# A change to a kernel

A Trainium2 kernel in raw Bass. Each change is traced through the code before it is run; then its result is given, and at the end why.

## The inputs

The reference program's inputs, by name, type and shape:

~~~text
x: float32 [8, 128, 128]
ctx_1024: float32 [8, 77, 128]
mask_1x1xSxS2_bk1: bool [1, 1, 128, 77]
L0_attn_ln_gamma: float32 [128]
L0_attn_ln_beta: float32 [128]
L0_attn_w_qkv: float32 [128, 384]
L0_attn_b_qkv: float32 [384]
L0_attn_w_out: float32 [128, 128]
L0_attn_b_out: float32 [128]
L0_xattn_Wq: float32 [128, 128]
L0_xattn_Wkv: float32 [128, 256]
L0_xattn_Wp: float32 [128, 128]
L0_xattn_bp: float32 [128]
L0_xattn_ln_g: float32 [8]
L0_xattn_ln_b: float32 [8]
L0_ffn_gate_w: float32 [8, 128]
L0_ffn_down_w: float32 [8, 64, 128]
L0_ffn_down_b: float32 [8, 64]
L0_ffn_up_w: float32 [8, 128, 64]
L0_ffn_up_b: float32 [8, 128]
L1_attn_ln_w: float32 [128]
L1_attn_ln_b: float32 [128]
L1_attn_r_w1: float32 [128, 64]
L1_attn_r_b1: float32 [64]
L1_attn_r_w2: float32 [64, 1]
L1_attn_r_b2: float32 [1]
L1_attn_Wq: float32 [128, 128]
L1_attn_bq: float32 [128]
L1_attn_Wk: float32 [128, 128]
L1_attn_bk: float32 [128]
L1_attn_Wv: float32 [128, 128]
L1_attn_bv: float32 [128]
L1_attn_Wo: float32 [128, 128]
L1_attn_bo: float32 [128]
L1_attn_in_w: float32 [128, 512]
L1_attn_conv_w: float32 [256, 4]
L1_attn_conv_b: float32 [256]
L1_attn_xproj_w: float32 [256, 40]
L1_attn_dt_w: float32 [8, 256]
L1_attn_dt_b: float32 [256]
L1_attn_A_log: float32 [256, 16]
L1_attn_Dp: float32 [256]
L1_attn_out_w: float32 [256, 128]
L1_xattn_W_q: float32 [128, 128]
L1_xattn_W_k: float32 [128, 128]
L1_xattn_W_v: float32 [128, 128]
L1_xattn_W_o: float32 [128, 128]
L1_ffn_gate_w: float32 [128, 8]
L1_ffn_Wg: float32 [8, 128, 256]
L1_ffn_Wu: float32 [8, 128, 256]
L1_ffn_Wd: float32 [8, 256, 128]
~~~

## The kernel

This version passes the check below. Parts that the changes do not touch are left out, as marked.

~~~python
from contextlib import ExitStack
import math
import numpy as np
import concourse.bass as bass
from concourse import mybir
F32 = mybir.dt.float32
BF16 = mybir.dt.bfloat16
U8 = mybir.dt.uint8
ALU = mybir.AluOpType
ACT = mybir.ActivationFunctionType
AX = mybir.AxisListType
B, T, D = 8, 128, 128
H, HD = 16, 8
G = 4
J = H // G
NU = B * G
NC = 77
VW = 32
HB = B // 2
E0, BN = 8, 64
KSEL = T // 4
TS = T - KSEL
DC, DS, DTR = 4, 16, 8
DIN = 2 * D
NH = DIN // 128
E1, IW = 8, 256
NI = IW // 128
EPS = 1e-5
MASKED = -1e30
class Ring:
    def __init__(self, banks, full, copied, jobs):
        self.banks, self.full, self.copied, self.jobs = banks, full, copied, jobs
        self.index = {name: n for n, name in enumerate(jobs)}
        self.filled = self.emptied = 0
    def fill(self, pe, name):
        n, size = self.filled, len(self.banks)
        assert self.jobs[n] == name, (self.jobs[n], name)
        if n >= size:
            pe.wait_ge(self.copied, n - size + 1)
        self.filled += 1
        return self.banks[n % size]
    def take(self, reader, name):
        n = self.emptied
        assert self.jobs[n] == name, (self.jobs[n], name)
        reader.wait_ge(self.full, n + 1)
        self.emptied += 1
        return self.banks[n % len(self.banks)]
    def wait_copied(self, eng, *names):
        eng.wait_ge(self.copied, max(self.index[n] for n in names) + 1)
    def drain(self, pe):
        if self.filled:
            pe.wait_ge(self.copied, self.filled)
class Count:
    def __init__(self, sem):
        self.sem, self.n = sem, 0
    def then(self, ins):
        ins.then_inc(self.sem, 1)
        self.n += 1
        return self.n
class Attention:
    def __init__(self, sem, name, nk, scale, kM, V, Wo, XB, Xout, masked=False):
        self.nk, self.scale, self.kM, self.V = nk, scale, kM, V
        self.Wo, self.XB, self.Xout, self.masked = Wo, XB, Xout, masked
# ... lines 64 to 70 left out
        self.pv_done = sem(f"{name}_pv_done")
        self.outT_copied = sem(f"{name}_outT_copied")
        self.out_ready = sem(f"{name}_out_ready")
        self.recip_ready = sem(f"{name}_recip_ready")
        self.normed = sem(f"{name}_normed")
        self.normedT_ready = sem(f"{name}_normedT_ready")
        self.normedT_copied = sem(f"{name}_normedT_copied")
        self.proj_ready = sem(f"{name}_proj_ready")
        self.residual_ready = sem(f"{name}_residual_ready")
# ... lines 80 to 85 left out
ACT_JOBS = (["x0T.0", "q1.0", "k1.0", "x0T.1", "q1.1", "k1.1", "ctxT.0", "ctxT.1", "W5T", "down3T", "up3T",
# ... lines 87 to 93 left out
DVE_JOBS = (["v1.0", "v1.1", "kv.0", "kv.1", "kv.2", "kv.3", "v5.0", "v5.1", "q2.0", "q2.1"]
            + ["logits8", "cT", "cexp", "up.0", "up.1"]
            + ["cumU", "va", "BC.0", "BC.1", "dposA.0", "dposA.1", "dposS.0", "dposS.1", "dl.0", "dl.1", "logits6"])
def build(nc, a, out):
    ctx = ExitStack()
    with ctx:
        _build(nc, ctx, a, out)
def _build(nc, ctx, a, out):
    def sb(name, shape, dt=F32):
        return ctx.enter_context(nc.sbuf_tensor(name, shape, dt))
    def sem(name):
        return ctx.enter_context(nc.semaphore(name))
    PS = ctx.enter_context(nc.psum_tensor("PS", [128, 8, 512], F32))
    ident = sb("ident", [128, 128])
    identb = sb("identb", [128, 128], BF16)
    before = sb("before", [128, 128])
    after = sb("after", [128, 128])
# ... lines 111 to 117 left out
    earlier = sb("earlier", [8, 8, 8])
# ... lines 119 to 137 left out
    rw1 = sb("rw1", [128, D // 2]); rb1 = sb("rb1", [D // 2, 1]); rw2 = sb("rw2", [D // 2, 1]); rb2 = sb("rb2", [128, 1])
    Wqkvo4 = sb("Wqkvo4", [128, 4, D]); bqk4 = sb("bqk4", [128, 2]); bv4 = sb("bv4", [128, D])
    posbias = sb("posbias", [128, D])
    inw4 = sb("inw4", [128, 2 * DIN]); convw = sb("convw", [128, DIN, DC]); convb = sb("convb", [128, NH])
    convin = sb("convin", [128, DC, DIN])
    xproj = sb("xproj", [128, NH, DTR + 2 * DS]); dtw = sb("dtw", [DTR, DIN]); dtb = sb("dtb", [128, NH])
    Alog = sb("Alog", [128, NH, DS]); Aneg = sb("Aneg", [128, NH, DS]); Dp = sb("Dp", [128, NH])
    outw4 = sb("outw4", [128, NH, D]); diagD = sb("diagD", [128, NH, 128])
    gate6 = sb("gate6", [128, E1])
    Wgu = [sb(f"Wgu{i}", [128, 2, IW]) for i in range(2)]
    Wd6 = [sb(f"Wd6_{i}", [128, NI, D]) for i in range(2)]
    X = [sb(f"X{i}", [128, B, D]) for i in range(2)]
    XH = sb("XH", [128, B, D])
    XB = sb("XB", [128, B, D])
    xT = sb("xT", [128, B, T])
    ctxT = sb("ctxT", [128, B, NC])
    qT = sb("qT", [128, B, T])
    qG = sb("qG", [128, 2, G, T])
    big = sb("big", [128, J * B * T + B * H * VW])
    kM1 = big[:, 0:J * B * T].rearrange("p (j b t) -> p j b t", j=J, b=B)
    V1 = big[:, J * B * T:].rearrange("p (b h w) -> p b h w", b=B, h=H)
    kM2 = sb("kM2", [128, J, B, NC]); V2full = sb("V2", [128, B * H * VW]); V2 = V2full[0:NC].rearrange("p (b h w) -> p b h w", b=B, h=H)
    kM5 = sb("kM5", [128, J, B, NC]); V5 = sb("V5", [NC, B, H, VW])
    mb1 = sb("mb1", [128, J]); sc2 = sb("sc2", [128, J]); sh2 = sb("sh2", [128, J]); mb4 = sb("mb4", [128, J])
    qc = sb("qc", [128, B, D]); sq = sb("sq", [128, B, D])
    hss = sb("hss", [128, B * H]); hvar = sb("hvar", [128, B * H]); hr0 = sb("hr0", [128, B * H]); hr1 = sb("hr1", [128, B * H])
    wmean = sb("wmean", [128, 2, H])
    Eb = sb("Eb", [128, 3, J, 128]); PT = sb("PT", [128, 3, J, 128]); mx = sb("mx", [128, 3, J])
    outT = sb("outT", [128, G, 128]); rs = sb("rs", [128, 2, H]); oN = sb("oN", [128, 2, D]); oNT = sb("oNT", [128, 2, D])
    R = sb("R", [128, B, D]); st = sb("st", [128, B, 6]); mv = sb("mv", [128, B, 2]); ve = sb("ve", [128, B]); rstd = sb("rstd", [128, B])
    ld = {k: sem(f"loaded_{k}") for k in ("x0", "x1", "a1", "ctx", "l2", "l5", "l3", "l4", "ssm", "g6", "bc4")}
    expert_loaded = [sem("expert_loaded0"), sem("expert_loaded1")]
    stored = sem("stored")
    const_ready = sem("const_ready")
    aring = Ring([0, 1, 2, 3], sem("act_bank_full"), sem("act_bank_copied"), ACT_JOBS)
    dring = Ring([4, 5, 6, 7], sem("dve_bank_full"), sem("dve_bank_copied"), DVE_JOBS)
    dve_step, act_step, pool_step = Count(sem("dve_step")), Count(sem("act_step")), Count(sem("pool_step"))
    ln_var, ln_rstd = sem("ln_var"), sem("ln_rstd")
    ev = {}
    def event(name):
        if name not in ev:
            ev[name] = sem(name)
        return ev[name]
    at1 = Attention(sem, "at1", T, 1 / math.sqrt(HD), kM1, V1, Wo1[:], XB, X[1])
    at2 = Attention(sem, "at2", NC, math.sqrt(HD), kM2, V2, Wp2[:], XB, X[0])
    at5 = Attention(sem, "at5", NC, 1 / math.sqrt(HD), kM5, V5, W5T[:, 3, :], X[0], X[1], masked=True)
    def bank4(i, p=128):
        return PS[0:p, i, :].rearrange("p (b t) -> p b t", b=4)
    x_src = a["x"].rearrange("b t d -> t b d")
    def col(ap):
        return ap.rearrange("(p o) -> p o", o=1)
    def row(ap, p=128):
        return ap.rearrange("(o n) -> o n", o=1).to_broadcast([p, ap.shape[0]])
# ... lines 191 to 227 left out
    def loaded(eng, *keys):
        for k in keys:
            eng.wait_ge(ld[k], need[k])
    def load(eng, *keys):
        for k in keys:
            for dst, src in loads[k]:
                eng.dma_start(dst, src, allow_slow_non_contiguous=True).then_inc(ld[k], 16)
    W768 = B * TS
    du = untransposed[:].rearrange("p (h n) -> p h n", h=NH)
# ... lines 237 to 239 left out
    def spare(t):
        return t[:].rearrange("p b d -> p (b d)")[:, 0:W768]
# ... lines 242 to 245 left out
    NDA, NDB, NHS, NHC = len(dA), len(dBu), len(hst), len(hC)
# ... lines 247 to 253 left out
    PADT = DC - 1 + T
# ... lines 255 to 269 left out
    BC, BC3 = Ebflat[:, 0:W768], Ebflat[:, W768:].bitcast(BF16)[:, 0:W768]
    BCh, BCm = sqb[:, 0:W768], sqb[:, W768:2 * W768]
    dpos = qc
    hid = big[:, 0:4 * B * T].rearrange("p (t n) -> p t n", t=4)
    pooledT = sb("pooledT", [128, B])
    g8 = sb("g8", [8, 8]); m8 = sb("m8", [8, 1]); c8 = sb("c8", [8, 8]); t64 = sb("t64", [8, 8, 8]); e64 = sb("e64", [8, 8, 8])
    r8 = sb("r8", [8, 8]); cT = sb("cT", [8, 8]); cexp = sb("cexp", [128, 4, B])
    aff = sb("aff", [128, B, E1]); am = sb("am", [128, B])
    hidE = [big[:, i * NI * B * T:(i + 1) * NI * B * T].rearrange("p (i n) -> p i n", i=NI) for i in range(2)]
    silu6 = [kM2flat[:, i * 512:(i + 1) * 512] for i in range(4)]
    block = ctx.enter_context(nc.Block())
    @block.sync
    def _(sp):
        load(sp, "x0", "x1", "a1", "l2", "l5", "l4", "g6")
        for e in range(E1):
            if e >= 2:
                sp.wait_ge(event("down_ready"), 2 * (e - 1))
            src = a["L1_ffn_Wg"][e], a["L1_ffn_Wu"][e]
            for i in range(2):
                sp.dma_start(Wgu[e % 2][:, i, :], src[i]).then_inc(expert_loaded[e % 2], 16)
            sp.dma_start(Wd6[e % 2][:], a["L1_ffn_Wd"][e].rearrange("(i p) d -> p i d", p=128))\
                .then_inc(expert_loaded[e % 2], 16)
        for c in range(2):
            sp.wait_ge(event("out_ready"), c + 1)
            sp.dma_start(out.rearrange("b t d -> t b d")[:, c * HB:(c + 1) * HB, :],
                         X[0][:, c * HB:(c + 1) * HB, :]).then_inc(stored, 16)
        sp.wait_ge(stored, 32)
    @block.gpsimd
    def _(pool):
        load(pool, "ctx", "l3", "ssm", "bc4")
        P_ = nc.gpsimd
        def step(ins):
            pool.wait_ge(pool_step.sem, pool_step.then(ins))
        def affine(t, op, pattern, multiplier=1):
            return P_.affine_select(out=t, in_=t, compare_op=op, fill=1.0, base=0, pattern=pattern,
                                    channel_multiplier=multiplier)
# ... lines 306 to 333 left out
        def rstds():
            for c in range(2):
                pool.wait_ge(ln_var, powers.n + 1)
                h = slice(c * HB, (c + 1) * HB)
                powers.then(P_.tensor_tensor(out=rstd[:, h], in0=ve[:, h], in1=neg_half[:], op=ALU.pow))
        def attention_pool(at, query_jobs):
            def queries(b):
                aring.wait_copied(pool, query_jobs[b // HB])
                if b >= 2:
                    pool.wait_ge(at.scores_ready, G * (b - 1))
                P_.tensor_tensor(out=qG[:, b % 2], in0=qT[:, b, :].rearrange("p (o t) -> p o t", o=1).to_broadcast([128, G, T]),
                                 in1=groupmask[:].rearrange("p (g o) -> p g o", o=1).to_broadcast([128, G, T]), op=ALU.mult)\
                    .then_inc(at.queries_ready, 1)
# ... lines 347 to 355 left out
        def wide(bias):
            return bias[:].rearrange("p (o n) -> p o n", o=1).to_broadcast([128, B, D])
# ... lines 358 to 394 left out
    def _(act):
        A_ = nc.scalar.activation
        def step(ins):
            act.wait_ge(act_step.sem, act_step.then(ins))
        def copy_out(name, dst, view, func=ACT.Identity, **kw):
            A_(dst, view(aring.take(act, name)), func, **kw).then_inc(aring.copied, 1)
        def masked(name, dst, view, scale, shift):
            i = aring.take(act, name)
            for j in range(J):
                ins = A_(dst(j), view(i), ACT.Identity, scale=scale[:, j:j + 1],
                         **({"bias": shift[:, j:j + 1]} if shift is not None else {}))
            ins.then_inc(aring.copied, 1)
        def bank_full(i):
            return PS[:, i, :]
        def bank_ctx(i):
            return PS[:, i, 0:HB * NC].rearrange("p (b n) -> p b n", b=HB)
        def half(t, c):
            return t[:, c * HB:(c + 1) * HB, :]
        def attention_scalar(at):
            nk = at.nk
            for s in range(NU + 12):
                if s < NU:
                    act.wait_ge(at.shifted, s + 1)
                    A_(Eb[:, s % 3, :, 0:nk], Eb[:, s % 3, :, 0:nk], ACT.Exp, scale=at.scale).then_inc(at.exp_ready, 1)
                if 1 <= s <= NU:
                    u = s - 1
                    act.wait_ge(at.probsT_ready, u + 1)
                    if u >= 3:
                        act.wait_ge(at.pv_done, u - 2)
                    A_(PT[0:nk, u % 3, :, :], bank4(3 + u % 2, nk), ACT.Copy).then_inc(at.probsT_copied, 1)
                if s >= 5 and (s - 5) % G == 0 and (s - 5) // G < B:
                    b = (s - 5) // G
                    act.wait_ge(at.pv_done, G * b + G)
                    if b:
                        act.wait_ge(at.out_ready, b)
                    A_(outT[:], bank4(5), ACT.Copy).then_inc(at.outT_copied, 1)
                if s >= 8 and (s - 8) % G == 0 and (s - 8) // G < B:
                    b = (s - 8) // G
                    act.wait_ge(at.normedT_ready, b + 1)
                    if b >= 2:
                        act.wait_ge(at.proj_ready, b - 1)
                    A_(oNT[:, b % 2, :], PS[:, 7, 0:128], ACT.Copy).then_inc(at.normedT_copied, 1)
        def head_rstd(rows, ready, name):
            act.wait_ge(event(ready), 1)
            step(A_(hr0[0:rows], hss[0:rows], ACT.Ln, scale=1.0 / HD, bias=eps_col[0:rows]))
            A_(hr0[0:rows], hr0[0:rows], ACT.Exp, scale=-0.5).then_inc(event(name), 1)
        act.wait_ge(const_ready, 1)
        loaded(act, "a1")
        act.wait_ge(event("small1"), 1)
        for c in range(2):
            copy_out(f"x0T.{c}", half(xT, c), bank4, scale=gamma1[:], bias=beta1[:])
# ... lines 446 to 455 left out
        head_rstd(NC, "k_ss", "k_rstd")
        act.wait_ge(event("small2"), 1)
        for c in range(2):
            masked(f"k2.{c}", lambda j: kM2[:, j, c * HB:(c + 1) * HB, :], bank_ctx, sc2, sh2)
# ... lines 460 to 466 left out
        for c in range(2):
            copy_out(f"x2T.{c}", half(xT, c), bank4)
        dring.wait_copied(act, "logits8")
        A_(g8[:], g8[:], ACT.Exp).then_inc(event("gate3_exp"), 1)
        for c in range(2):
            for t in range(4):
# ... lines 473 to 490 left out
        copy_out("qa", qTa, lambda i: PS[:, i, 0:B * KSEL].rearrange("p (b k) -> p b k", b=B), bias=bqk4[:, 0:1])
        act.wait_ge(event("small4"), 1)
        masked("ka", lambda j: kMa[:, j, :, :], lambda i: PS[:, i, 0:B * KSEL].rearrange("p (b k) -> p b k", b=B),
                    headmask, mb4)
        for c in range(2):
            copy_out(f"dt.{c}", dtp[:, c * W384:(c + 1) * W384], lambda i: PS[0:DTR, i, 0:W384])
        for h in range(NH):
            for c in range(2):
                i = aring.take(act, f"delta.{h}.{c}")
                w = slice(c * W384, (c + 1) * W384)
                A_(sp_abs[:, h, w], PS[:, i, 0:W384], ACT.Abs, bias=dtb[:, h:h + 1])
                A_(sp_relu[:, h, w], PS[:, i, 0:W384], ACT.Relu, bias=dtb[:, h:h + 1]).then_inc(aring.copied, 1)
        act.wait_ge(aring.copied, aring.emptied)
        step(A_(sp_exp, sp_abs, ACT.Exp, scale=-1.0))
        A_(sp_log, sp_exp, ACT.Ln, bias=1.0).then_inc(event("softplus_parts"), 1)
        loaded(act, "ssm")
        A_(Aneg[:], Alog[:], ACT.Exp).then_inc(event("a_exp"), 1)
        act.wait_ge(event("pa_shifted"), 1)
        A_(Pa, Pa, ACT.Exp, scale=1 / math.sqrt(HD)).then_inc(event("pa_exp"), 1)
        copy_out("oaT", oaT, lambda i: PS[:, i, 0:256].rearrange("p (b t) -> p b t", b=2))
        def decay(n):
            s, h = n // NH, n % NH
            if n >= NDA:
                act.wait_ge(event("h_ready"), n - NDA + 1)
            A_(dA[n % NDA].rearrange("p (b t) -> p b t", b=B)[:, :, 1:TS],
               delta[:, h, :].rearrange("p (b t) -> p b t", b=B)[:, :, 1:TS],
               ACT.Exp, scale=Aneg[:, h, s:s + 1]).then_inc(event("dA_ready"), 1)
        act.wait_ge(event("delta_ready"), 1)
        for s in range(DS):
            act.wait_ge(event("bc_ready"), s + 1)
            if s >= 2:
                act.wait_ge(event("dBu_ready"), NH * (s - 1))
            A_(Bsb[s % 2].rearrange("p (c n) -> p c n", c=2), PS[:, 4:6, 0:W384], ACT.Copy)\
                .then_inc(event("b_copied"), 1)
            if s >= 2:
                act.wait_ge(event("hC_ready"), NH * (s - 1))
            A_(Csb[s % 2].rearrange("p (c n) -> p c n", c=2), PS[:, 6:8, 0:W384], ACT.Copy)\
                .then_inc(event("c_copied"), 1)
# ... lines 529 to 535 left out
        for c in range(2):
            copy_out(f"x5T.{c}", half(xT, c), bank4)
        dring.wait_copied(act, "logits6")
        A_(aff[:], aff[:], ACT.Exp).then_inc(event("aff_exp"), 1)
        for k in range(E1 * NI * 2):
            act.wait_ge(event("gate_ready"), k + 1)
            if k >= 4:
                act.wait_ge(event("hidden_ready"), k - 3)
            A_(silu6[k % 4], PS[:, k % 2, :], ACT.Silu).then_inc(event("silu_ready"), 1)
    @block.vector
    def _(dve):
        V_ = nc.vector
        def step(ins):
            dve.wait_ge(dve_step.sem, dve_step.then(ins))
        def take(name):
            return dring.take(dve, name)
        def bank_full(i, p=128, n=512):
            return PS[0:p, i, 0:n]
        def half(t, c):
            return t[:, c * HB:(c + 1) * HB, :]
        var_sent = Count(ln_var)
        def norm_halves(src, dst, done, halves=(0, 1)):
            for c in halves:
                for b in range(c * HB, (c + 1) * HB):
# ... lines 560 to 565 left out
            for c in halves:
                dve.wait_ge(ln_rstd, var_sent.n - len(halves) + halves.index(c) + 1)
                for b in range(c * HB, (c + 1) * HB):
                    ins = V_.tensor_scalar(dst[:, b, :], src[:, b, :], mv[:, b, 0:1], rstd[:, b:b + 1],
                                           ALU.subtract, ALU.mult)
                ins.then_inc(event(done), 1)
        def centre(W, k):
            w = W.rearrange("p (h d) -> p h d", h=H)
            step(V_.tensor_reduce(wmean[:, k, :], w, axis=AX.X, op=ALU.add))
            step(V_.tensor_scalar(wmean[:, k, :], wmean[:, k, :], 1.0 / HD, None, ALU.mult))
            return V_.tensor_tensor(w, w, wmean[:, k, :].rearrange("p (h o) -> p h o", o=1).to_broadcast([128, H, HD]),
                                    ALU.subtract)
# ... lines 578 to 587 left out
            step(V_.tensor_tensor(hr1[0:rows], hr1[0:rows], hr0[0:rows], ALU.mult))
            V_.tensor_tensor(sq[0:rows].rearrange("p b (h d) -> p (b h) d", d=HD),
                             qc[0:rows].rearrange("p b (h d) -> p (b h) d", d=HD),
                             hr1[0:rows].rearrange("p (n o) -> p n o", o=1).to_broadcast([rows, B * H, HD]),
                             ALU.mult).then_inc(event(done), 1)
        def attention_vector(at):
            nk = at.nk
            def scores(u):
                return PS[:, u % 3, 0:J * nk].rearrange("p (j k) -> p j k", j=J)
            for s in range(-1, NU + 16):
                if s + 1 < NU:
                    u = s + 1
                    dve.wait_ge(at.scores_ready, u + 1)
                    if u >= 3:
                        dve.wait_ge(at.shifted, u - 2)
                    V_.tensor_reduce(mx[:, u % 3, :], scores(u), axis=AX.X, op=ALU.max).then_inc(at.max_ready, 1)
                if 0 <= s < NU:
                    dve.wait_ge(at.max_ready, s + 1)
                    if s >= 3:
                        dve.wait_ge(at.probsT_ready, s - 2)
                    V_.tensor_tensor(Eb[:, s % 3, :, 0:nk], scores(s),
                                     mx[:, s % 3, :].rearrange("p (j o) -> p j o", o=1).to_broadcast([128, J, nk]),
                                     ALU.subtract).then_inc(at.shifted, 1)
                def row_of(lag):
                    b = (s - lag) // G
                    return b if s >= lag and (s - lag) % G == 0 and b < B else None
                if (b := row_of(6)) is not None:
                    dve.wait_ge(at.out_ready, b + 1)
                    if b >= 2:
                        dve.wait_ge(at.normed, b - 1)
                    o = PS[:, 6, :].rearrange("p (h w) -> p h w", h=H)
                    ins = V_.reciprocal(rs[:, b % 2, :].rearrange("p (h o) -> p h o", o=1), o[:, :, HD:HD + 1])
                    if at.masked:
                        step(ins)
                        ins = V_.tensor_scalar(rs[:, b % 2, :], rs[:, b % 2, :], anykey[:], None, ALU.mult)
                    ins.then_inc(at.recip_ready, 1)
                if (b := row_of(7)) is not None:
                    dve.wait_ge(at.recip_ready, b + 1)
                    if b >= 2:
                        dve.wait_ge(at.normedT_ready, b - 1)
                    o = PS[:, 6, :].rearrange("p (h w) -> p h w", h=H)
                    V_.tensor_tensor(oN[:, b % 2, :].rearrange("p (h d) -> p h d", h=H), o[:, :, 0:HD],
                                     rs[:, b % 2, :].rearrange("p (h o) -> p h o", o=1).to_broadcast([128, H, HD]),
                                     ALU.mult).then_inc(at.normed, 1)
                if (b := row_of(10)) is not None:
                    dve.wait_ge(at.proj_ready, b + 1)
                    V_.tensor_tensor(R[:, b, :], at.XB[:, b, :], PS[:, 7, 128:256], ALU.add)\
                        .then_inc(at.residual_ready, 1)
                if (b := row_of(11)) is not None:
                    dve.wait_ge(at.residual_ready, b + 1)
                    V_.bn_stats(st[:, b, :], R[:, b, :]).then_inc(at.stats_ready, 1)
                if (b := row_of(12)) is not None:
                    dve.wait_ge(at.stats_ready, b + 1)
                    V_.bn_aggr(mv[:, b, :], st[:, b, :]).then_inc(at.var_ready, 1)
                if (b := row_of(13)) is not None:
                    dve.wait_ge(at.var_ready, b + 1)
                    V_.tensor_scalar(ve[:, b:b + 1], mv[:, b, 1:2], EPS, None, ALU.add).then_inc(at.eps_ready, 1)
                if (b := row_of(15)) is not None:
                    dve.wait_ge(at.rstd_ready, b + 1)
                    V_.tensor_scalar(at.Xout[:, b, :], R[:, b, :], mv[:, b, 0:1], rstd[:, b:b + 1],
                                     ALU.subtract, ALU.mult).then_inc(at.x_ready, 1)
        def wide(v, shape):
            return v.rearrange("p (b o) -> p b o", o=1).to_broadcast(shape)
        dve.wait_ge(const_ready, 1)
        step(V_.tensor_reduce(headmask[:], ident[:].rearrange("p (g j d) -> p j g d", g=G, j=J), axis=AX.XY, op=ALU.add))
        V_.tensor_reduce(groupmask[:], ident[:].rearrange("p (g c) -> p g c", g=G), axis=AX.X, op=ALU.add)\
            .then_inc(event("groupmask"), 1)
# ... lines 655 to 680 left out
        for c in range(2):
            V_.tensor_copy(V5[:, c * HB:(c + 1) * HB, :, 0:HD],
                           bank4(take(f"v5.{c}"), NC).rearrange("p b (h d) -> p b h d", h=H)).then_inc(dring.copied, 1)
        head_norm(NC, "k_sq", "k_ss", "k_rstd", "kn_ready")
        dve.wait_ge(at1.xb_ready, 1)
# ... lines 686 to 724 left out
        for c in range(2):
            V_.tensor_tensor(half(R, c), half(X[0], c), bank4(take(f"up.{c}")), ALU.add).then_inc(dring.copied, 1)
        dve.wait_ge(dring.copied, dring.emptied)
        norm_halves(R, X[1], "x3")
# ... lines 729 to 797 left out
        def scan(m):
            dve.wait_ge(event("dBu_ready"), m + 1)
            dve.wait_ge(event("dA_ready"), m + 1)
            if m >= NHS:
                dve.wait_ge(event("hC_ready"), m - NHS + 1)
            V_.tensor_tensor_scan(hst[m % NHS], dA[m % NDA], dBu[m % NDB], 0.0, ALU.mult, ALU.add)\
                .then_inc(event("h_ready"), 1)
# ... lines 805 to 821 left out
        for c in range(2):
            i = take(f"dl.{c}")
            V_.scalar_tensor_tensor(half(R, c), half(X[1], c), 2.0, bank4(i), ALU.mult, ALU.add).then_inc(dring.copied, 1)
        dve.wait_ge(dring.copied, dring.emptied)
        norm_halves(R, X[0], "x4")
# ... lines 827 to 830 left out
        step(V_.tensor_reduce(am[:], lg, axis=AX.X, op=ALU.max))
        V_.tensor_tensor(aff[:], lg, wide(am[:], [128, B, E1]), ALU.subtract).then_inc(dring.copied, 1)
        dve.wait_ge(dring.copied, dring.emptied)
        dve.wait_ge(event("aff_exp"), 1)
# ... lines 835 to 838 left out
        for e in range(E1 + 1):
            if e < E1:
                for k in range(NI * 2):
# ... lines 842 to 845 left out
                    if e >= 2:
                        dve.wait_ge(event("down_ready"), 2 * (e - 1))
                    V_.tensor_tensor(hidE[e % 2][:, i, c * 512:(c + 1) * 512], silu6[n % 4], PS[:, 2 + n % 2, :],
                                     ALU.mult).then_inc(event("hidden_ready"), 1)
            if e >= 1:
                p = e - 1
                for c in range(2):
                    dve.wait_ge(event("down_ready"), 2 * p + c + 1)
                    for b4 in range(HB):
                        b = c * HB + b4
                        if p >= 1:
                            dve.wait_ge(event("summed"), B * (p - 1) + b + 1)
                        V_.scalar_tensor_tensor(R[:, b, :], PS[:, 4 + (2 * p + c) % 4, b4 * D:(b4 + 1) * D],
                                                aff[:, b, p:p + 1], (R if p else X[1])[:, b, :],
                                                ALU.mult, ALU.add).then_inc(event("summed"), 1)
        dve.wait_ge(event("summed"), B * E1)
        norm_halves(R, X[0], "out_ready")
    @block.tensor
    def _(pe):
        M_ = nc.tensor.matmul
        def fill(ring, name):
            return ring.fill(pe, name)
        def half(t, c):
            return t[:, c * HB:(c + 1) * HB, :]
        def flat(ap):
            return ap.rearrange("p b t -> p (b t)")
        def transposes(name, srcs, rows, cols):
            i = fill(aring, name)
            for k, src in enumerate(srcs):
                ins = nc.tensor.transpose(PS[0:cols, i, k * rows:(k + 1) * rows], src, ident[0:rows, 0:rows])
            ins.then_inc(aring.full, 1)
        def product(ring, name, lhsT, rhs, rows=128, cols=512):
            i = fill(ring, name)
            M_(PS[0:rows, i, 0:cols], lhsT, rhs, start=True, stop=True).then_inc(ring.full, 1)
        def row_products(ring, name, lhsTs, rhs, rows=128, width=D):
            i = fill(ring, name)
            for k, lhsT in enumerate(lhsTs):
                ins = M_(PS[0:rows, i, k * width:(k + 1) * width], lhsT, rhs, start=True, stop=True)
            ins.then_inc(ring.full, 1)
        def x_transposed(stage, X_, ready, per_half):
            for c in range(2):
                pe.wait_ge(ready, per_half * (c + 1))
                transposes(f"{stage}.{c}", [X_[:, b, :] for b in range(c * HB, (c + 1) * HB)], 128, 128)
        def attention_tensor(at):
            nk = at.nk
            aring.drain(pe)
            dring.drain(pe)
            for s in range(-2, NU + 12):
                if s + 2 < NU:
                    u = s + 2
                    b, g = u // G, u % G
                    if u >= 3:
                        pe.wait_ge(at.shifted, u - 2)
                    if g == 0:
                        pe.wait_ge(at.queries_ready, b + 1)
                    dst = PS[:, u % 3, 0:J * nk].rearrange("p (j k) -> p j k", j=J)
                    ins = M_(dst, qG[:, b % 2, g, :], at.kM[:, :, b, :], start=True, stop=not at.masked)
                    if at.masked:
                        ins = M_(dst, identb[:], maskneg[:].rearrange("p (o k) -> p o k", o=1).to_broadcast([128, J, nk]),
                                 start=False, stop=True)
                    ins.then_inc(at.scores_ready, 1)
                if 0 <= s < NU:
                    pe.wait_ge(at.exp_ready, s + 1)
                    if s >= 2:
                        pe.wait_ge(at.probsT_copied, s - 1)
                    for j in range(J):
                        ins = nc.tensor.transpose(PS[0:nk, 3 + s % 2, 128 * j:128 * j + 128], Eb[:, s % 3, j, 0:nk], ident[:])
                    ins.then_inc(at.probsT_ready, 1)
                if 1 <= s <= NU:
                    u = s - 1
                    b, g = u // G, u % G
                    pe.wait_ge(at.probsT_copied, u + 1)
                    if g == 0 and b:
                        pe.wait_ge(at.outT_copied, b)
                    for j in range(J):
                        ins = M_(PS[32 * j:32 * j + 32, 5, 128 * g:128 * g + 128], at.V[0:nk, b, J * g + j, :],
                                 PT[0:nk, u % 3, j, :], start=True, stop=True)
                    ins.then_inc(at.pv_done, 1)
                def row_of(lag):
                    b = (s - lag) // G
                    return b if s >= lag and (s - lag) % G == 0 and b < B else None
                if (b := row_of(6)) is not None:
                    pe.wait_ge(at.outT_copied, b + 1)
                    if b:
                        pe.wait_ge(at.normed, b)
                    for g in range(G):
                        ins = nc.tensor.transpose(PS[:, 6, 128 * g:128 * g + 128], outT[:, g, :], ident[:])
                    ins.then_inc(at.out_ready, 1)
                if (b := row_of(8)) is not None:
                    pe.wait_ge(at.normed, b + 1)
                    if b:
                        pe.wait_ge(at.normedT_copied, b)
                    nc.tensor.transpose(PS[:, 7, 0:128], oN[:, b % 2, :], ident[:]).then_inc(at.normedT_ready, 1)
                if (b := row_of(9)) is not None:
                    pe.wait_ge(at.normedT_copied, b + 1)
                    if b:
                        pe.wait_ge(at.residual_ready, b)
                    M_(PS[:, 7, 128:256], oNT[:, b % 2, :], at.Wo, start=True, stop=True).then_inc(at.proj_ready, 1)
            pe.wait_ge(at.residual_ready, B)
        pe.wait_ge(const_ready, 1)
        loaded(pe, "a1")
        for c in range(2):
            pe.wait_ge(event("xh1"), c + 1)
            transposes(f"x0T.{c}", [XH[:, b, :] for b in range(c * HB, (c + 1) * HB)], 128, 128)
            aring.wait_copied(pe, f"x0T.{c}")
            product(aring, f"q1.{c}", Wqkv1[:, 0:D], half(xT, c))
            product(aring, f"k1.{c}", Wqkv1[:, D:2 * D], half(xT, c))
# ... lines 953 to 991 left out
        i = fill(dring, "cT")
        nc.tensor.transpose(PS[0:8, i, 0:8], c8[:], ident[0:8, 0:8]).then_inc(dring.full, 1)
        dring.wait_copied(pe, "cT")
        i = fill(dring, "cexp")
        for t in range(4):
            ins = M_(PS[:, i, t * B:(t + 1) * B], spread8[:, t * 128:(t + 1) * 128], cT[:], start=True, stop=True)
        ins.then_inc(dring.full, 1)
        for c in range(2):
            pe.wait_ge(event("hid_scaled"), 4 * (c + 1))
            i = fill(dring, f"up.{c}")
            for b4 in range(HB):
# ... lines 1003 to 1006 left out
                ins = M_(dst, cT[:, b:b + 1].to_broadcast([8, 128]), upb3[:], start=False, stop=True)
            ins.then_inc(dring.full, 1)
        loaded(pe, "l4")
        x_transposed("xnT", XH, event("xh4"), 1)
# ... lines 1011 to 1021 left out
        for c in range(2):
            i = fill(aring, f"xpT.{c}")
            for b4 in range(HB):
                ins = M_(PS[:, i, b4 * T:(b4 + 1) * T], XH[:, c * HB + b4, :], Perm[:, c * HB + b4, :], start=True, stop=True)
            ins.then_inc(aring.full, 1)
        loaded(pe, "ssm")
        pe.wait_ge(event("ssm_weights"), 1)
        aring.wait_copied(pe, "xpT.1")
        W384 = HB * TS
        for h in range(NH):
            for c in range(2):
                i = fill(aring, f"conv.{h}.{c}")
                for j in range(DC):
                    ins = M_(PS[:, i, 0:W384], convin[:, j, 128 * h:128 * h + 128],
                             xpT[:, c * HB:(c + 1) * HB, j:j + TS], start=(j == 0), stop=(j == DC - 1))
                ins.then_inc(aring.full, 1)
        for h in range(NH):
            for c in range(2):
# ... lines 1040 to 1050 left out
        for c in range(2):
            w = slice(c * W384, (c + 1) * W384)
            i = fill(aring, f"dt.{c}")
            for h in range(NH):
                ins = M_(PS[0:DTR, i, 0:W384], xproj[:, h, 0:DTR], xc[:, h, w], start=(h == 0), stop=(h == NH - 1))
            ins.then_inc(aring.full, 1)
        for c in range(2):
            w = slice(c * W384, (c + 1) * W384)
            i = fill(dring, f"BC.{c}")
            for h in range(NH):
                ins = M_(PS[0:96, i, 0:W384], xprojBC[:, h, :], xc[:, h, w], start=(h == 0), stop=(h == NH - 1))
            ins.then_inc(dring.full, 1)
        aring.wait_copied(pe, "dt.1")
        for h in range(NH):
# ... lines 1065 to 1086 left out
        for c in range(2):
            i = fill(dring, f"dposA.{c}")
            for b4 in range(HB):
                ins = M_(PS[TS:T, i, b4 * D:(b4 + 1) * D], oaT[:, c, 32 * b4:32 * b4 + 32], Wqkvo4[:, 3, :],
                         start=True, stop=True)
            ins.then_inc(dring.full, 1)
        aring.drain(pe)
        for h in range(NH):
# ... lines 1095 to 1098 left out
        def spread(s):
            if s:
                pe.wait_ge(event("b_copied"), s)
                pe.wait_ge(event("c_copied"), s)
            for k in range(2):
                for c in range(2):
                    ins = M_(PS[:, 4 + 2 * k + c, 0:W384], part_pick[:, DS * k + s:DS * k + s + 1].to_broadcast([96, 128]),
                             BC3[:, c * W384:(c + 1) * W384], start=True, stop=True)
            ins.then_inc(event("bc_ready"), 1)
        def accumulate(s):
            for h in range(NH):
                n = NH * s + h
                pe.wait_ge(event("hC_ready"), n + 1)
                for c in range(2):
                    ins = M_(PS[:, 2 * h + c, 0:W384], ident[:], hC[n % NHC][:, c * W384:(c + 1) * W384], start=False,
                             stop=(s == DS - 1))
                ins.then_inc(event("hC_used"), 1)
# ... lines 1116 to 1122 left out
        for c in range(2):
            i = fill(dring, f"dposS.{c}")
            for b4 in range(HB):
                b = c * HB + b4
                for h in range(NH):
                    ins = M_(PS[0:TS, i, b4 * D:(b4 + 1) * D], xc[:, h, b * TS:(b + 1) * TS], outw4[:, h, :],
                             start=(h == 0), stop=(h == NH - 1))
            ins.then_inc(dring.full, 1)
        for c in range(2):
            dring.wait_copied(pe, f"dposS.{c}")
            i = fill(dring, f"dl.{c}")
            for b4 in range(HB):
                b = c * HB + b4
                ins = M_(PS[:, i, b4 * D:(b4 + 1) * D], PermT[:, b, :], dpos[:, b, :], start=True, stop=True)
            ins.then_inc(dring.full, 1)
        x_transposed("x4T", X[0], event("x4"), 1)
        for c in range(2):
            aring.wait_copied(pe, f"x4T.{c}")
            product(aring, f"q5.{c}", W5T[:, 0, :], half(xT, c))
        attention_tensor(at5)
        loaded(pe, "g6")
        x_transposed("x5T", X[1], at5.x_ready, HB)
        aring.wait_copied(pe, "x5T.1")
        row_products(dring, "logits6", [xT[:, b, :] for b in range(B)], gate6[:], width=E1)
        dring.drain(pe)
        def down(e):
            w = Wd6[e % 2]
            for c in range(2):
                if 2 * e + c >= 4:
                    pe.wait_ge(event("summed"), B * (e - 2) + HB * (c + 1))
                pe.wait_ge(event("hidden_ready"), NI * 2 * (e + 1))
                for b4 in range(HB):
                    b = c * HB + b4
                    for i in range(NI):
                        ins = M_(PS[:, 4 + (2 * e + c) % 4, b4 * D:(b4 + 1) * D], hidE[e % 2][:, i, b * T:(b + 1) * T],
                                 w[:, i, :], start=(i == 0), stop=(i == NI - 1))
                ins.then_inc(event("down_ready"), 1)
        for e in range(E1):
            pe.wait_ge(expert_loaded[e % 2], 48 * (e // 2 + 1))
            for i in range(NI):
                for c in range(2):
                    n = e * NI * 2 + 2 * i + c
                    if n >= 2:
                        pe.wait_ge(event("silu_ready"), n - 1)
                    M_(PS[:, n % 2, :], Wgu[e % 2][:, 0, i * 128:(i + 1) * 128], half(xT, c), start=True, stop=True)\
                        .then_inc(event("gate_ready"), 1)
                    if n >= 2:
                        pe.wait_ge(event("hidden_ready"), n - 1)
                    M_(PS[:, 2 + n % 2, :], Wgu[e % 2][:, 1, i * 128:(i + 1) * 128], half(xT, c), start=True, stop=True)\
                        .then_inc(event("up_ready"), 1)
            if e:
                down(e - 1)
        down(E1 - 1)
_INS = [
    'x', 'ctx_1024', 'mask_1x1xSxS2_bk1', 'L0_attn_ln_gamma', 'L0_attn_ln_beta', 'L0_attn_w_qkv', 'L0_attn_b_qkv',
    'L0_attn_w_out', 'L0_attn_b_out', 'L0_xattn_Wq', 'L0_xattn_Wkv', 'L0_xattn_Wp', 'L0_xattn_bp',
    'L0_xattn_ln_g', 'L0_xattn_ln_b', 'L0_ffn_gate_w', 'L0_ffn_down_w', 'L0_ffn_down_b', 'L0_ffn_up_w',
    'L0_ffn_up_b', 'L1_attn_ln_w', 'L1_attn_ln_b', 'L1_attn_r_w1', 'L1_attn_r_b1', 'L1_attn_r_w2', 'L1_attn_r_b2',
# ... lines 1181 to 1185 left out
_SHAPE = (B, T, D)
def kernel(**inputs):
# ... lines 1188 to 1191 left out
    for name in _INS:
# ... lines 1193 to 1196 left out
        args[name] = nc.dram_tensor(f"in_{name}", x.shape, mybir.dt.from_np(x.dtype), kind="ExternalInput").ap()
    out = nc.dram_tensor("out_x", _SHAPE, F32, kind="ExternalOutput").ap()
# ... lines 1199 to 1201 left out
~~~

## The check

Each version is built for the chip and then run in the instruction-level simulator with its race detector on. The run must end, and the outputs must be finite and agree with the reference within bounds. A version can fail by a data race, a semaphore race, a deadlock, NaN or inf, wrong values, a read of memory that it has not written, or a refusal by the build. The simulator fills memory that was never written with NaN and refuses most reads of bytes that still belong to an earlier tile.

## Change 1, to the kernel above

~~~diff
--- before.py
+++ after.py
@@ -144,8 +144,6 @@
     Alog = sb("Alog", [128, NH, DS]); Aneg = sb("Aneg", [128, NH, DS]); Dp = sb("Dp", [128, NH])
     outw4 = sb("outw4", [128, NH, D]); diagD = sb("diagD", [128, NH, 128])
     gate6 = sb("gate6", [128, E1])
-    Wgu = [sb(f"Wgu{i}", [128, 2, IW]) for i in range(2)]
-    Wd6 = [sb(f"Wd6_{i}", [128, NI, D]) for i in range(2)]
     X = [sb(f"X{i}", [128, B, D]) for i in range(2)]
     XH = sb("XH", [128, B, D])
     XB = sb("XB", [128, B, D])
@@ -166,7 +164,7 @@
     outT = sb("outT", [128, G, 128]); rs = sb("rs", [128, 2, H]); oN = sb("oN", [128, 2, D]); oNT = sb("oNT", [128, 2, D])
     R = sb("R", [128, B, D]); st = sb("st", [128, B, 6]); mv = sb("mv", [128, B, 2]); ve = sb("ve", [128, B]); rstd = sb("rstd", [128, B])
     ld = {k: sem(f"loaded_{k}") for k in ("x0", "x1", "a1", "ctx", "l2", "l5", "l3", "l4", "ssm", "g6", "bc4")}
-    expert_loaded = [sem("expert_loaded0"), sem("expert_loaded1")]
+    experts_loaded = sem("experts_loaded")
     stored = sem("stored")
     const_ready = sem("const_ready")
     aring = Ring([0, 1, 2, 3], sem("act_bank_full"), sem("act_bank_copied"), ACT_JOBS)
@@ -276,19 +274,18 @@
     r8 = sb("r8", [8, 8]); cT = sb("cT", [8, 8]); cexp = sb("cexp", [128, 4, B])
     aff = sb("aff", [128, B, E1]); am = sb("am", [128, B])
     hidE = [big[:, i * NI * B * T:(i + 1) * NI * B * T].rearrange("p (i n) -> p i n", i=NI) for i in range(2)]
+    Wg6 = V2full[:, 0:E1 * IW].rearrange("p (e n) -> p e n", e=E1)
+    Wu6 = V2full[:, E1 * IW:2 * E1 * IW].rearrange("p (e n) -> p e n", e=E1)
+    Wd6 = big[:, 2 * NI * B * T:2 * NI * B * T + E1 * NI * D].rearrange("p (e n) -> p e n", e=E1 * NI)
     silu6 = [kM2flat[:, i * 512:(i + 1) * 512] for i in range(4)]
     block = ctx.enter_context(nc.Block())
     @block.sync
     def _(sp):
         load(sp, "x0", "x1", "a1", "l2", "l5", "l4", "g6")
-        for e in range(E1):
-            if e >= 2:
-                sp.wait_ge(event("down_ready"), 2 * (e - 1))
-            src = a["L1_ffn_Wg"][e], a["L1_ffn_Wu"][e]
-            for i in range(2):
-                sp.dma_start(Wgu[e % 2][:, i, :], src[i]).then_inc(expert_loaded[e % 2], 16)
-            sp.dma_start(Wd6[e % 2][:], a["L1_ffn_Wd"][e].rearrange("(i p) d -> p i d", p=128))\
-                .then_inc(expert_loaded[e % 2], 16)
+        sp.wait_ge(dring.full, dring.index["dl.1"] + 1)
+        sp.dma_start(Wg6, a["L1_ffn_Wg"].rearrange("e d n -> d e n")).then_inc(experts_loaded, 16)
+        sp.dma_start(Wu6, a["L1_ffn_Wu"].rearrange("e d n -> d e n")).then_inc(experts_loaded, 16)
+        sp.dma_start(Wd6, a["L1_ffn_Wd"].rearrange("e (i p) d -> p (e i) d", p=128)).then_inc(experts_loaded, 16)
         for c in range(2):
             sp.wait_ge(event("out_ready"), c + 1)
             sp.dma_start(out.rearrange("b t d -> t b d")[:, c * HB:(c + 1) * HB, :],
@@ -412,7 +409,7 @@
             return t[:, c * HB:(c + 1) * HB, :]
         def attention_scalar(at):
             nk = at.nk
-            for s in range(NU + 12):
+            for s in range(NU + 15):
                 if s < NU:
                     act.wait_ge(at.shifted, s + 1)
                     A_(Eb[:, s % 3, :, 0:nk], Eb[:, s % 3, :, 0:nk], ACT.Exp, scale=at.scale).then_inc(at.exp_ready, 1)
@@ -422,14 +419,15 @@
                     if u >= 3:
                         act.wait_ge(at.pv_done, u - 2)
                     A_(PT[0:nk, u % 3, :, :], bank4(3 + u % 2, nk), ACT.Copy).then_inc(at.probsT_copied, 1)
-                if s >= 5 and (s - 5) % G == 0 and (s - 5) // G < B:
-                    b = (s - 5) // G
-                    act.wait_ge(at.pv_done, G * b + G)
-                    if b:
-                        act.wait_ge(at.out_ready, b)
-                    A_(outT[:], bank4(5), ACT.Copy).then_inc(at.outT_copied, 1)
-                if s >= 8 and (s - 8) % G == 0 and (s - 8) // G < B:
-                    b = (s - 8) // G
+                for k in range(2):
+                    if s >= 3 + 2 * k and (s - 3 - 2 * k) % G == 0 and (s - 3 - 2 * k) // G < B:
+                        b = (s - 3 - 2 * k) // G
+                        act.wait_ge(at.pv_done, G * b + 2 * k + 2)
+                        if b:
+                            act.wait_ge(at.out_ready, b)
+                        A_(outT[:, 2 * k:2 * k + 2, :], bank4(5)[:, 2 * k:2 * k + 2, :], ACT.Copy).then_inc(at.outT_copied, 1)
+                if s >= 11 and (s - 11) % G == 0 and (s - 11) // G < B:
+                    b = (s - 11) // G
                     act.wait_ge(at.normedT_ready, b + 1)
                     if b >= 2:
                         act.wait_ge(at.proj_ready, b - 1)
@@ -594,7 +592,7 @@
             nk = at.nk
             def scores(u):
                 return PS[:, u % 3, 0:J * nk].rearrange("p (j k) -> p j k", j=J)
-            for s in range(-1, NU + 16):
+            for s in range(-1, NU + 20):
                 if s + 1 < NU:
                     u = s + 1
                     dve.wait_ge(at.scores_ready, u + 1)
@@ -611,7 +609,7 @@
                 def row_of(lag):
                     b = (s - lag) // G
                     return b if s >= lag and (s - lag) % G == 0 and b < B else None
-                if (b := row_of(6)) is not None:
+                if (b := row_of(8)) is not None:
                     dve.wait_ge(at.out_ready, b + 1)
                     if b >= 2:
                         dve.wait_ge(at.normed, b - 1)
@@ -621,7 +619,7 @@
                         step(ins)
                         ins = V_.tensor_scalar(rs[:, b % 2, :], rs[:, b % 2, :], anykey[:], None, ALU.mult)
                     ins.then_inc(at.recip_ready, 1)
-                if (b := row_of(7)) is not None:
+                if (b := row_of(9)) is not None:
                     dve.wait_ge(at.recip_ready, b + 1)
                     if b >= 2:
                         dve.wait_ge(at.normedT_ready, b - 1)
@@ -629,20 +627,20 @@
                     V_.tensor_tensor(oN[:, b % 2, :].rearrange("p (h d) -> p h d", h=H), o[:, :, 0:HD],
                                      rs[:, b % 2, :].rearrange("p (h o) -> p h o", o=1).to_broadcast([128, H, HD]),
                                      ALU.mult).then_inc(at.normed, 1)
-                if (b := row_of(10)) is not None:
+                if (b := row_of(14)) is not None:
                     dve.wait_ge(at.proj_ready, b + 1)
                     V_.tensor_tensor(R[:, b, :], at.XB[:, b, :], PS[:, 7, 128:256], ALU.add)\
                         .then_inc(at.residual_ready, 1)
-                if (b := row_of(11)) is not None:
+                if (b := row_of(15)) is not None:
                     dve.wait_ge(at.residual_ready, b + 1)
                     V_.bn_stats(st[:, b, :], R[:, b, :]).then_inc(at.stats_ready, 1)
-                if (b := row_of(12)) is not None:
+                if (b := row_of(16)) is not None:
                     dve.wait_ge(at.stats_ready, b + 1)
                     V_.bn_aggr(mv[:, b, :], st[:, b, :]).then_inc(at.var_ready, 1)
-                if (b := row_of(13)) is not None:
+                if (b := row_of(17)) is not None:
                     dve.wait_ge(at.var_ready, b + 1)
                     V_.tensor_scalar(ve[:, b:b + 1], mv[:, b, 1:2], EPS, None, ALU.add).then_inc(at.eps_ready, 1)
-                if (b := row_of(15)) is not None:
+                if (b := row_of(19)) is not None:
                     dve.wait_ge(at.rstd_ready, b + 1)
                     V_.tensor_scalar(at.Xout[:, b, :], R[:, b, :], mv[:, b, 0:1], rstd[:, b:b + 1],
                                      ALU.subtract, ALU.mult).then_inc(at.x_ready, 1)
@@ -890,7 +888,7 @@
             nk = at.nk
             aring.drain(pe)
             dring.drain(pe)
-            for s in range(-2, NU + 12):
+            for s in range(-2, NU + 15):
                 if s + 2 < NU:
                     u = s + 2
                     b, g = u // G, u % G
@@ -915,8 +913,8 @@
                     u = s - 1
                     b, g = u // G, u % G
                     pe.wait_ge(at.probsT_copied, u + 1)
-                    if g == 0 and b:
-                        pe.wait_ge(at.outT_copied, b)
+                    if g % 2 == 0 and b:
+                        pe.wait_ge(at.outT_copied, 2 * (b - 1) + g // 2 + 1)
                     for j in range(J):
                         ins = M_(PS[32 * j:32 * j + 32, 5, 128 * g:128 * g + 128], at.V[0:nk, b, J * g + j, :],
                                  PT[0:nk, u % 3, j, :], start=True, stop=True)
@@ -925,18 +923,18 @@
                     b = (s - lag) // G
                     return b if s >= lag and (s - lag) % G == 0 and b < B else None
                 if (b := row_of(6)) is not None:
-                    pe.wait_ge(at.outT_copied, b + 1)
+                    pe.wait_ge(at.outT_copied, 2 * (b + 1))
                     if b:
                         pe.wait_ge(at.normed, b)
                     for g in range(G):
                         ins = nc.tensor.transpose(PS[:, 6, 128 * g:128 * g + 128], outT[:, g, :], ident[:])
                     ins.then_inc(at.out_ready, 1)
-                if (b := row_of(8)) is not None:
+                if (b := row_of(10)) is not None:
                     pe.wait_ge(at.normed, b + 1)
                     if b:
                         pe.wait_ge(at.normedT_copied, b)
                     nc.tensor.transpose(PS[:, 7, 0:128], oN[:, b % 2, :], ident[:]).then_inc(at.normedT_ready, 1)
-                if (b := row_of(9)) is not None:
+                if (b := row_of(12)) is not None:
                     pe.wait_ge(at.normedT_copied, b + 1)
                     if b:
                         pe.wait_ge(at.residual_ready, b)
@@ -1146,7 +1144,6 @@
         row_products(dring, "logits6", [xT[:, b, :] for b in range(B)], gate6[:], width=E1)
         dring.drain(pe)
         def down(e):
-            w = Wd6[e % 2]
             for c in range(2):
                 if 2 * e + c >= 4:
                     pe.wait_ge(event("summed"), B * (e - 2) + HB * (c + 1))
@@ -1155,20 +1152,20 @@
                     b = c * HB + b4
                     for i in range(NI):
                         ins = M_(PS[:, 4 + (2 * e + c) % 4, b4 * D:(b4 + 1) * D], hidE[e % 2][:, i, b * T:(b + 1) * T],
-                                 w[:, i, :], start=(i == 0), stop=(i == NI - 1))
+                                 Wd6[:, NI * e + i, :], start=(i == 0), stop=(i == NI - 1))
                 ins.then_inc(event("down_ready"), 1)
+        pe.wait_ge(experts_loaded, 3 * 16)
         for e in range(E1):
-            pe.wait_ge(expert_loaded[e % 2], 48 * (e // 2 + 1))
             for i in range(NI):
                 for c in range(2):
                     n = e * NI * 2 + 2 * i + c
                     if n >= 2:
                         pe.wait_ge(event("silu_ready"), n - 1)
-                    M_(PS[:, n % 2, :], Wgu[e % 2][:, 0, i * 128:(i + 1) * 128], half(xT, c), start=True, stop=True)\
+                    M_(PS[:, n % 2, :], Wg6[:, e, i * 128:(i + 1) * 128], half(xT, c), start=True, stop=True)\
                         .then_inc(event("gate_ready"), 1)
                     if n >= 2:
                         pe.wait_ge(event("hidden_ready"), n - 1)
-                    M_(PS[:, 2 + n % 2, :], Wgu[e % 2][:, 1, i * 128:(i + 1) * 128], half(xT, c), start=True, stop=True)\
+                    M_(PS[:, 2 + n % 2, :], Wu6[:, e, i * 128:(i + 1) * 128], half(xT, c), start=True, stop=True)\
                         .then_inc(event("up_ready"), 1)
             if e:
                 down(e - 1)
~~~

### Trace

1. The hunks, in order.
 - `Wgu` and `Wd6` lose their own SBUF.
 - One semaphore `experts_loaded` replaces two.
 - `Wg6`, `Wu6` become views of `V2full`, and `Wd6` a view of `big`.
 - SP waits on `dring.full`, then issues three DMAs.
 - ACT's attention loop copies `outT` (bank 5) in two halves at lags 3 and 5. The `oNT` copy (bank 7) moves from lag 8 to 11.
 - DVE lags: 6→8, 7→9, 10→14, 11→15, 12→16, 13→17, 15→19. The loop ends are longer.
 - PE: PV waits per half of bank 5, the lag-6 wait doubles, 8→10 and 9→12 (bank 7).
 - The expert loop reads the new views after one wait for 48.

2. Shapes of the new views. `V2full` has B*H*VW = 4096 columns. `Wg6` takes 0:2048 and `Wu6` 2048:4096. `big` has 8192 columns, `hidE` uses 0:2048 and 2048:4096, and `Wd6` uses 4096:6144. There is no overlap, and `silu6` is in `kM2flat`. SBUF use shrinks.

3. DMA operands. `"e d n -> d e n"` gives 128 partitions with contiguous 256-element runs. `"e (i p) d -> p (e i) d"` merges e (step 32768, count 8) with i (step 16384, count 2). Since 2 × 16384 = 32768, the merged dim is one step of 16384, count 16. The destination index `NI * e + i` matches it.

4. Can the weight DMA overwrite something still read? SP waits for `dring.index["dl.1"] + 1`, and only PE jobs in ring order increment `dring.full`. `dl.1` follows `dring.wait_copied(pe, "dposS.1")` and the scan's `hC_ready` waits. at5 uses `kM5` and `V5`, so neither `V2full` nor `big` is among its printed operands. Aliases in the left-out lines are not decidable, but the printed users of V1 and V2 are at1 and at2, long finished.

5. Semaphore arithmetic for the weights. Three DMAs add 48 in total, and PE waits for `3 * 16`. All three must be complete for that value, so intermediate mixtures do not matter. The removed `down_ready` wait on SP protected a double buffer that no longer exists. This closes.

6. Does the new schedule deadlock among the printed engines?
 - PE at s=4b+1 (g=0) waits `outT_copied` 2b-1, given by ACT at s=4b-1.
 - PE at s=4b+3 (g=2) waits 2b, given by ACT at 4b+1.
 - PE at 6+4b waits 2b+2, given by ACT at 5+4b after `pv_done` 4b+4, which PE gives at 4b+4. Its `normed` b comes from DVE at 5+4b.
 - PE at 10+4b waits `normed` b+1 (DVE 9+4b). PE at 12+4b waits `normedT_copied` b+1 (ACT 11+4b) and `residual_ready` b (DVE 10+4b).
 - Last trips, b=7: proj at 40 < 47, ACT at 39 < 47, DVE at 47 < 52.

 No cycle appears here. The pool's loop that gives `rstd_ready` is left out and unchanged, while `eps_ready` now comes four steps later. If the pool put a late row's power ahead of a query that PE needs sooner, a cycle could arise; the lines to decide it are not printed.

7. Buffers. `outT` half 0 for row b waits `out_ready` b, so the previous transposes have read it. `oN[b % 2]` waits `normedT_ready` b-1, and `oNT[b % 2]` waits `proj_ready` b-1. All three reuses are covered.

8. Bank 5: does ACT read it while PE writes it? Take b=0. ACT at s=3 first copies PT for u=2, raising `probsT_copied` to 3. It then waits `pv_done` 2 and copies `bank4(5)[:, 0:2, :]`. PE at s=3 runs PV u=2 (g=2), which waits `probsT_copied` 3 and, with b=0, nothing else. It writes `PS[32 * j:32 * j + 32, 5, 256:384]` in all four quadrants. Nothing orders this write with ACT's read of columns 0:256. The columns are disjoint, but the bank and all quadrants are the same.

9. The same for a middle row, b=3. PE's g=2 (u=14) waits `outT_copied` 6, which is row 2's second half, and `probsT_copied` 15. ACT raises 15 at s=15 just before it reads half 0 of row 3. So the overlap recurs on every row. At g=0 of row b the wait is 2(b-1)+1, so half 1 of the previous row may also still be unread when PE writes half 0. Before the change ACT read bank 5 only after `G * b + G` and PE wrote only after `outT_copied` b, so the bank was never shared.

10. What this means. The Trainium skill's page on PSUM states that a TensorE write and a ScalarE read of one bank × quadrant collide even at disjoint columns. It says the hardware does not arbitrate, and it advises guarding by bank rather than by address. By bytes alone the accesses do not overlap, so a detector that compares only bytes would be silent; the check names bank conflicts among data races.

11. Bank 7 with the new lags. Residual b (DVE, lag 14) reads `PS[:, 7, 128:256]` at s=14+4b. PE's transpose for row b+1, at s=14+4b, writes `PS[:, 7, 0:128]` after `normed` b+2, which DVE gives at 13+4b, before that residual. Formerly residual b (10+4b) preceded normed b+1 (11+4b) in DVE's queue. Nothing now orders the pair, for example b=0: residual 0 against transpose 1. ACT's lag-11 copy for row b+1 also reads bank 7 while that residual may still run. This is a second bank conflict, again at disjoint columns.

12. Weighing. The weights' views, counts and printed waits hold. First met is bank 5 at s=3 of at1: PE writes columns 256:384 while ACT reads 0:256, released by the same ACT step. Bank 7 follows later. A pass needs a detector that ignores banks when columns are disjoint; a deadlock through the left-out pool loop is the lesser possibility. The forecast is a data race by PSUM bank conflict, with real doubt about the granularity.

Verdict before the run: it fails with a data race (chance of passing: 42 in 100).

### Result

The version failed with a data race.

~~~text
PsumBankConflict: PSUM bank conflict (core 0): PE WRITE(PS) and the earlier Activation READ(PS) both use PSUM bank 5, partitions 0-31, and nothing orders them: the earlier instruction is Activation instruction #44 and engine PE is only synchronized with Activation instructions through #43.
Prior Instruction I-549 : ACT Activation wait:S[at1_pv_done]>=2 out=[dt.float32@outT_set:[[512, 128], [1, 256]]] in=[dt.float32@PS_set+2560:[[4096, 128], [1, 256]], 0, 1, 0] func=ActivationFunctionType.Copy  update:S[at1_outT_copied]++1
Current Instruction I-3546 :  PE Matmult wait:S[at1_probsT_copied]>=3 out=[dt.float32@PS_set+2816:[[4096, 32], [1, 128]]] in=[dt.float32@PT_set+1024:[[1536, 128], [1, 128]], dt.float32@big_set+4352:[[8192, 128], [1, 32]]] start_tensor_calc=True stop_tensor_calc=True tile_size=(128, 32) tile_position=(0, 0) 
~~~

## Trying a fix

Steps 8 and 9 found it: Activation #44 is the half copy after `at1_pv_done` >= 2, reading `PS` from byte 2560's two 128-column groups of bank 5; the Matmult for g=2, waiting only `at1_probsT_copied` >= 3, writes them beside it. PE must wait for every earlier half copy. Step 11's bank 7 pair needs `residual_ready` too.

~~~diff
--- before.py
+++ after.py
@@ -914,6 +914,6 @@
                     b, g = u // G, u % G
                     pe.wait_ge(at.probsT_copied, u + 1)
-                    if g % 2 == 0 and b:
-                        pe.wait_ge(at.outT_copied, 2 * (b - 1) + g // 2 + 1)
+                    if g % 2 == 0 and b + g:
+                        pe.wait_ge(at.outT_copied, 2 * b + g // 2)
                     for j in range(J):
                         ins = M_(PS[32 * j:32 * j + 32, 5, 128 * g:128 * g + 128], at.V[0:nk, b, J * g + j, :],
@@ -934,4 +934,5 @@
                     if b:
                         pe.wait_ge(at.normedT_copied, b)
+                        pe.wait_ge(at.residual_ready, b)
                     nc.tensor.transpose(PS[:, 7, 0:128], oN[:, b % 2, :], ident[:]).then_inc(at.normedT_ready, 1)
                 if (b := row_of(12)) is not None:
~~~

PE at s=4b+3 now waits for count 2b+1, and at s=4b+5 for 2b+2; ACT gives both in the same steps from earlier `pv_done` counts, so no cycle forms. The bank 7 wait at s=4b+10 needs DVE's residual of that step, whose projection came at 4b+8. The main risk is the pool's left-out loop, where `eps_ready` coming four steps later may close a cycle; left-out aliases of the weight views are a smaller one. Chance of passing: 70 in 100.

The patched version passed the check.

The run shows that with both edits the kernel ends and the detector reports no unordered use of a bank; it was not run on a chip. The patch cures the fault, at the price of the split's overlap: neither half copy can run beside the next PV write to bank 5. The `residual_ready` wait for bank 7 was not tested alone. "byte 2560" is false: the offset counts fp32 elements, 5 × 512. The forecast's pool doubt guessed at left-out lines.

## Why change 1 failed

The deciding rule is the Trainium skill's PSUM page: a TensorE write and a ScalarE read of one bank × quadrant collide even at disjoint columns. A chip could be harmed too, when the two accesses meet in time.

The first kernel copied only after `at.pv_done, G * b + G`, and PE began the next row only after `at.outT_copied, b`.

The trace in hindsight. Steps 8 to 10 decided it. The result settles step 10's doubt: the detector reports an unordered use of one bank even where no byte is shared. Step 10's closing words, "the check names bank conflicts among data races", are false: the check as printed names a data race and says nothing of banks, so only the message shows it.

Step 11's ACT part is overstated: "ACT's lag-11 copy for row b+1 also reads bank 7 while that residual may still run". For b=0 to 4, ACT at s=15+4b (below 32) first waits for `shifted` 16+4b, which DVE issues after residual b at 14+4b; only b=5 and 6 lack that wait. Its "normed b+1 (11+4b)" gives the row; as a count, the form used just before it, that is `normed` b+2.

Its PE transpose against residual b recounts correctly, though no run showed it; the patched version orders it with `pe.wait_ge(at.residual_ready, b)` before the transpose. Step 6's deadlock doubt rested on the left-out pool loop; the patched version, with the late lags kept, ends.

To carry over. When two engines use one PSUM bank, as when its evacuation is split or when lags move its readers past its next writer, check their order per bank × quadrant rather than per column, including the first trip, where guards such as `and b` are skipped.
